# A change to a kernel

A Trainium2 kernel in raw Bass. Each change is traced through the code before it is run; then its result is given, and at the end why.

## The inputs

From the reference program:

~~~python
kernel_name = 'mk_pixart_seq_d4_seqx_r8_c75a26'
~~~

The reference program's inputs, by name, type and shape:

~~~text
x: float32 [16, 256, 128]
ctx_1024: float32 [16, 1601, 128]
cond_1024: float32 [16, 128]
L0_xcond_Wq: float32 [128, 128]
L0_xcond_bq: float32 [128]
L0_xcond_Wkv: float32 [128, 256]
L0_xcond_bkv: float32 [256]
L0_xcond_Wp: float32 [128, 128]
L0_xcond_bp: float32 [128]
L0_xcond_Wss_q: float32 [128, 256]
L0_xcond_bss_q: float32 [256]
L0_xcond_Wss_kv: float32 [128, 256]
L0_xcond_bss_kv: float32 [256]
L1_xcond_adaln_w: float32 [128, 768]
L1_xcond_adaln_b: float32 [768]
L1_xcond_qkv_w: float32 [128, 384]
L1_xcond_qkv_b: float32 [384]
L1_xcond_sa_proj_w: float32 [128, 128]
L1_xcond_sa_proj_b: float32 [128]
L1_xcond_q_w: float32 [128, 128]
L1_xcond_q_b: float32 [128]
L1_xcond_kv_w: float32 [128, 256]
L1_xcond_kv_b: float32 [256]
L1_xcond_ca_proj_w: float32 [128, 128]
L1_xcond_ca_proj_b: float32 [128]
L1_xcond_fc1_w: float32 [128, 512]
L1_xcond_fc1_b: float32 [512]
L1_xcond_fc2_w: float32 [512, 128]
L1_xcond_fc2_b: float32 [128]
L2_xcond_W_mod: float32 [128, 768]
L2_xcond_b_mod: float32 [768]
L2_xcond_W_qkv: float32 [128, 384]
L2_xcond_b_qkv: float32 [384]
L2_xcond_W_proj: float32 [128, 128]
L2_xcond_b_proj: float32 [128]
L2_xcond_W_qc: float32 [128, 128]
L2_xcond_b_qc: float32 [128]
L2_xcond_W_kvc: float32 [128, 256]
L2_xcond_b_kvc: float32 [256]
L2_xcond_W_cproj: float32 [128, 128]
L2_xcond_b_cproj: float32 [128]
L2_xcond_W_mlp1: float32 [128, 512]
L2_xcond_b_mlp1: float32 [512]
L2_xcond_W_mlp2: float32 [512, 128]
L2_xcond_b_mlp2: float32 [128]
L3_xcond_ln_gamma: float32 [128]
L3_xcond_ln_beta: float32 [128]
L3_xcond_Wq: float32 [128, 128]
L3_xcond_Wk: float32 [128, 128]
L3_xcond_Wv: float32 [128, 128]
L3_xcond_router_W: float32 [384, 3]
L3_xcond_router_b: float32 [3]
L3_xcond_e_w1: float32 [3, 384, 256]
L3_xcond_e_b1: float32 [3, 256]
L3_xcond_e_w2: float32 [3, 256, 128]
L3_xcond_e_b2: float32 [3, 128]
L3_xcond_gate_w1: float32 [384, 128]
L3_xcond_gate_b1: float32 [128]
L3_xcond_gate_w2: float32 [128, 128]
L3_xcond_gate_b2: float32 [128]
L3_xcond_out_w: float32 [128, 128]
L3_xcond_out_b: float32 [128]
~~~

## The kernel

This version passes the check below. Parts that the changes do not touch are left out, as marked.

~~~python
import numpy as np
import concourse.bass as bass
from concourse import mybir
from contextlib import ExitStack
B, N, D = 16, 256, 128
S = 1601
H, HD = 16, 8
G = 4
NG = H // G
R9 = 9 * HD
MR = 96
SCALE = float(HD) ** -0.5
MLPW = 4 * D
RH = 2 * D
E3 = 3
FULL = S // 128
LAST = S - FULL * 128
LN_EXP = "natural_log_exp_and_others"
CHUNKS = [(0, 401), (401, 400), (801, 400), (1201, 400)]
CROSS_TILES = [128] * FULL + [LAST]
# ... lines 21 to 32 left out
    cols, at = {}, 0
# ... lines 34 to 42 left out
    last, at3 = {}, 0
# ... lines 44 to 46 left out
        last[name] = (at3, n)
        at3 += n
    return cols, at, last, at3
COLS, NW, COLS3, NW3 = _columns()
SPLIT3 = COLS3["wq"][0]
NWM = NMOD * D + NMOD + B
class Count:
    def __init__(self, start, per, batches):
        self.start, self.per, self.batches = dict(start), per, batches
    def at(self, name, b, k):
        return self.start.get(name, 0) + b * self.per[name] + k
    def after(self):
        return {n: self.start.get(n, 0) + self.batches * p for n, p in self.per.items()}
class Phase:
    def __init__(self, name, start, before):
        self.name, self.before = name, before
# ... lines 63 to 65 left out
        self.nt = len(self.tiles)
# ... lines 67 to 95 left out
    def after(self):
        return self.c.after()
    def maximum_at(self, slot):
        t, n = slot
        spread = max(n - 2, 1)
# ... lines 101 to 117 left out
        self.ph, self.b, self.prev, self.nxt, self.misc = ph, b, prev, nxt, misc
# ... lines 119 to 141 left out
    last = B - 1
# ... lines 143 to 155 left out
class MlpPhase:
    def __init__(self, name, start):
        self.name = name
        self.mod, self.gate = ((8, 7), 9) if name == "m1" else ((14, 13), 15)
        self.c = Count(start, dict(
            mlp_mean=1, mlp_centered=1, mlp_squared=1, mlp_var=1, mlp_log=1, mlp_rstd=1, mlp_unit=1, mlp_normed=1,
            mlp_hidden=4, mlp_act=4, mlp_out=1, mlp_gated=1, stream_done=1), B // 2)
    def after(self):
        return self.c.after()
# ... lines 165 to 179 stand in the diff
    ds = bass.ds
    start = dict(probs_full=2, pv_done=2, heads_copied=2, mlp_centered=1, mlp_gated=1)
    start["misc_full"] = 0
# ... lines 183 to 185 left out
        before = plan[-1] if plan and isinstance(plan[-1], Phase) else None
        plan.append(Phase(name, start, before) if name in ATT else
                    MlpPhase(name, start) if name in MLP else LastPhase(start))
# ... lines 189 to 191 left out
    for k, ph in enumerate(plan):
# ... lines 193 to 195 left out
        ph.misc_after = misc
# ... lines 197 to 199 left out
    with ctx:
        def sb(name, shape, dt):
            return ctx.enter_context(nc.sbuf_tensor(name, shape, dt))
        sems = {}
        def sem(name):
            if name not in sems:
                sems[name] = ctx.enter_context(nc.semaphore(name))
            return sems[name]
        def wait(eng, name, n):
            if not (isinstance(n, int) and n <= 0):
                eng.wait_ge(sem(name), n)
        X = sb("X", [D, B * N], f32)
        W = sb("W", [128, NW], f32)
# ... lines 213 to 217 left out
        P = [sb("P%d" % k, [128, G * N], f32) for k in range(2)]
# ... lines 219 to 223 left out
        REST = sb("REST", [D, N + S], f32)
        RS = [sb("RS%d" % g, [128, N], f32) for g in range(NG)]
        ON = [sb("ON%d" % g, [128, N], f32) for g in range(NG)]
        REC = sb("REC", [128, N], f32)
        RDN = sb("RDN", [128, 2 * H], f32)
        RDX = sb("RDX", [128, 2 * NG * 128], f32)
        BPT = sb("BPT", [D, len(ATT)], f32)
        XU = sb("XU", [D, N], f32)
        XC = sb("XC", [D, 2 * N], f32)
        SQ = sb("SQ", [D, 2 * N], f32)
        LG = sb("LG", [D, 2 * N], f32)
        RSTD = sb("RSTD", [D, 2 * N], f32)
        XN = sb("XN", [D, 2 * N], f32)
        XM = sb("XM", [D, 2 * N], f32)
# ... lines 238 to 240 left out
        KVM = sb("KVM", [D, 2], f32)
        CR = sb("CR", [128, len(CROSS_TILES)], f32)
        CO = sb("CO", [128, len(CROSS_TILES)], f32)
        MX = sb("MX", [128, 2 * G, len(CHUNKS)], f32)
        NMF = sb("NMF", [128, 2 * G], f32)
        NMB = [sb("NMB%d" % k, [128, 2 * G, 2], bf16) for k in range(2)]
        XMA = sb("XMA", [D, B * N], f32)
        HM = [P[k][:, r * 2 * N:(r + 1) * 2 * N] for k in range(2) for r in range(2)]
        IDB = sb("IDB", [128, 128], bf16)
        bank = [ctx.enter_context(nc.psum_tensor("bank%d" % k, [128, 512], f32)) for k in range(8)]
        SC, OB, MB, MISC = bank[0:2], bank[2:4], bank[4:7], bank[7]
# ... lines 252 to 254 left out
        def w(name, k=0, n=None):
            at, width = COLS[name]
            return W[:, at + k:at + (width if n is None else k + n)]
# ... lines 258 to 277 left out
        HID.append(T3[:, 0:2 * N])
        PB = T3[:, 2 * N:8 * N].rearrange("p (e q) -> p e q", e=E3)
        NX = T3[:, 8 * N:10 * N]
# ... lines 281 to 288 stand in the diff
        RA = sb("RA", [D, B * E3], f32)
        HGB = sb("HGB", [D, 1], f32)
        RD = sb("RD", [128, 2], f32)
        LT = sb("LT", [128, 5, 2 * E3], f32)
        COND = WM[:, NMOD * (D + 1):NWM]
        def w3c(name, k=0, n=None):
            at, width = COLS3[name]
            src, at = (W3A, at) if at < SPLIT3 else (W3B, at - SPLIT3)
            return src[:, at + k:at + (width if n is None else k + n)]
# ... lines 298 to 301 left out
                pe.wait_ge(sem("mlp_centered"), at("mlp_centered", i, 0))
                nc.tensor.matmul(bank[0][:, :], w("mean"), X[:, ds(i * 2 * N, 2 * N)], start=True, stop=True).then_inc(
                    sem("mlp_mean"), 1)
                pe.wait_ge(sem("mlp_squared"), at("mlp_squared", i, 1))
                nc.tensor.matmul(bank[1][:, :], w("mean"), SQ[:, :], start=True, stop=True).then_inc(sem("mlp_var"), 1)
# ... lines 307 to 310 left out
                        pe.wait_ge(sem("mlp_gated"), at("mlp_gated", i, 0))
# ... lines 312 to 318 left out
        def mlp_scalar(act, ph):
            at = ph.c.at
            with act.Fori(0, B // 2) as i:
                act.wait_ge(sem("mlp_centered"), at("mlp_centered", i, 1))
# ... lines 323 to 328 left out
            with act.Fori(0, B // 2) as i:
                for c in range(4):
                    act.wait_ge(sem("mlp_hidden"), at("mlp_hidden", i, c + 1))
                    nc.scalar.activation(HM[c], bank[2 + c][:, :], ACT.Gelu_apprx_tanh,
                                         bias=w(ph.name + "b1", c, 1)).then_inc(sem("mlp_act"), 1)
            nc.scalar.preload_act_table_set(LN_EXP)
        def mlp_vector(dve, ph):
# ... lines 336 to 339 left out
                    sem("mlp_centered"), 1)
# ... lines 341 to 349 left out
            with dve.Fori(0, B // 2) as i:
                dve.wait_ge(sem("mlp_out"), at("mlp_out", i, 1))
                for r in range(2):
                    last = nc.vector.tensor_scalar(XC[:, r * N:(r + 1) * N], bank[6][:, r * N:(r + 1) * N],
                                                   w(ph.name + "b2"), modcol(ph.gate, i * 2 + r), ALU.add, ALU.mult)
                last.then_inc(sem("mlp_gated"), 1)
                dve.wait_ge(sem("mlp_gated"), at("mlp_gated", i, 1))
# ... lines 357 to 384 stand in the diff
            stream_ready(pe, before(ph))
            pe.wait_ge(sem("last_weights"), 32)
            for u in range(7):
                for_anchor = w3c("ew1", (2 * E3 + u // 2) * 2 * D + (u % 2) * D, D) if u < 6 else w3c("gw1", 2 * D, D)
                nc.tensor.matmul(bank[0][:, u * B:(u + 1) * B], for_anchor, COND, start=True, stop=True)
            for b in range(B):
                last = nc.tensor.matmul(bank[1][:, b * E3:(b + 1) * E3], COND[:, b:b + 1].to_broadcast([D, 128]),
# ... lines 392 to 464 stand in the diff
                        last = nc.tensor.matmul(bank[u][:, :], wt, src[:, :], start=(k == 0), stop=(k == 1))
                    last.then_inc(sem("l_hidden"), 1)
                for e in range(E3):
                    pe.wait_ge(sem("l_silu"), at2("l_silu", i, 2 * e + 2))
                    for k in range(2):
                        last = nc.tensor.matmul(bank[(7, 0, 1)[e]][:, :], w3c("ew2", (2 * e + k) * D, D), HID[2 * e + k],
                                                start=(k == 0), stop=(k == 1))
                    last.then_inc(sem("l_expert"), 1)
                pe.wait_ge(sem("l_silu"), at2("l_silu", i, 7))
                nc.tensor.matmul(bank[3][:, :], w3c("gw2"), HID[6], start=True, stop=True).then_inc(sem("l_g2"), 1)
                pe.wait_ge(sem("l_routed"), at2("l_routed", i, 3))
# ... lines 476 to 513 stand in the diff
                        last = nc.scalar.activation(HID[u][:, r * N:(r + 1) * N], bank[u][:, r * N:(r + 1) * N],
                                                    ACT.Silu, bias=EAP[:, u, r:r + 1])
                    last.then_inc(sem("l_silu"), 1)
# ... lines 517 to 522 stand in the diff
            nc.vector.tensor_tensor(EA[:, 0:6 * B].rearrange("p (u b) -> p u b", b=B),
                                    bank[0][:, 0:6 * B].rearrange("p (u b) -> p u b", b=B),
                                    w3c("eb1").unsqueeze(2).to_broadcast([D, 6, B]), ALU.add)
            nc.vector.tensor_scalar(EA[:, 6 * B:7 * B], bank[0][:, 6 * B:7 * B], w3c("gb1"), None, ALU.add)
            nc.vector.tensor_tensor(RA[:, :].rearrange("p (b e) -> p b e", e=E3),
                                    bank[1][:, 0:B * E3].rearrange("p (b e) -> p b e", e=E3),
                                    w3c("rb").unsqueeze(1).to_broadcast([D, B, E3]), ALU.add)
# ... lines 530 to 600 stand in the diff
                    nc.vector.scalar_tensor_tensor(out=dst[:, :], in0=bank[(7, 0, 1)[e]][:, :], scalar=w3c("eb2", e, 1),
                                                   in1=PB[:, e, :], op0=ALU.add, op1=ALU.mult).then_inc(sem("l_w"), 1)
                dve.wait_ge(sem("l_w"), at2("l_w", i, 3))
                nc.vector.tensor_tensor(XC[:, :], XC[:, :], XM[:, :], ALU.add).then_inc(sem("l_routed"), 1)
                dve.wait_ge(sem("l_routed"), at2("l_routed", i, 1))
                nc.vector.tensor_tensor(XN[:, :], XN[:, :], XC[:, :], ALU.add).then_inc(sem("l_routed"), 2)
                dve.wait_ge(sem("l_tanh"), at2("l_tanh", i, 1))
                nc.vector.tensor_scalar(RSTD[:, :], LG[:, :], 0.5, 0.5, ALU.mult, ALU.add).then_inc(sem("l_gate"), 1)
                dve.wait_ge(sem("l_gate"), at2("l_gate", i, 1))
                dve.wait_ge(sem("l_out"), at2("l_out", i, 1))
                nc.vector.scalar_tensor_tensor(out=XC[:, :], in0=bank[4][:, :], scalar=w3c("ob"), in1=RSTD[:, :],
                                               op0=ALU.add, op1=ALU.mult).then_inc(sem("l_delta"), 1)
                dve.wait_ge(sem("l_delta"), at2("l_delta", i, 1))
# ... lines 614 to 619 stand in the diff
            sp.dma_start(WM[:, :], wmod).then_inc(sem("wmod_loaded"), 16)
            sp.dma_start(W[:, :], wmain).then_inc(sem("weights_loaded"), 16)
            sp.dma_start(X[:, :], xT).then_inc(sem("x_loaded"), 16)
# ... lines 623 to 675 left out
                sp.dma_start(outT, X[:, :]).then_inc(sem("out_stored"), 16)
                sp.wait_ge(sem("out_stored"), 16)
# ... lines 678 to 705 left out
                    last = nc.tensor.matmul(MISC[:, 0:N], w("mean"), xcols(b), start=True, stop=True)
                elif name == "var":
                    pe.wait_ge(sem("squared"), at("squared", b, 1))
                    last = nc.tensor.matmul(MISC[:, 0:N], w("mean"), SQ[:, 0:N], start=True, stop=True)
# ... lines 710 to 712 left out
                    last = nc.tensor.matmul(MISC[:, 0:N], w(ph.name + "wq"), XM[:, 0:N], start=True, stop=True)
# ... lines 714 to 719 left out
                        last = nc.tensor.transpose(MISC[:, k * 128:(k + 1) * 128], CN[:, t, :], w("ident"))
# ... lines 721 to 742 left out
                        last = nc.tensor.matmul(MISC[:, k * 128:(k + 1) * 128], RDX[:, c:c + 128], w("ident"),
                                                start=True, stop=True)
# ... lines 745 to 761 left out
            def maximum(ph, b, g, j):
                at = ph.c.at
                if j == 0:
                    pe.wait_ge(sem("packed_loaded%d" % g), at("packed_loaded%d" % g, b, 64))
                    wait(pe, "rows_done", at("rows_done", b, 2 * g))
                if j >= len(MB):
                    pe.wait_ge(sem("max_done"), at("max_done", b, g * ph.nm + j - len(MB) + 1))
                dst = MB[j % len(MB)]
                if ph.cross:
                    r, c = j // len(CHUNKS), j % len(CHUNKS)
                    h, qt, (c0, n) = r // 2, r % 2, CHUNKS[c]
                    last = nc.tensor.matmul(dst[:, 0:n], QP[g][0:MR, h * N + qt * 128:h * N + qt * 128 + 128],
                                            KP[g][0:MR, h * ph.nk + c0:h * ph.nk + c0 + n], start=True, stop=True)
                else:
                    for qt in range(2):
                        last = nc.tensor.matmul(dst[:, qt * N:(qt + 1) * N],
                                                QP[g][0:MR, j * N + qt * 128:j * N + qt * 128 + 128],
                                                KP[g][0:MR, j * ph.nk:(j + 1) * ph.nk], start=True, stop=True)
                last.then_inc(sem("max_full"), 1)
# ... lines 781 to 847 left out
        def _(act):
            act.wait_ge(sem("weights_loaded"), 16)
            nc.scalar.preload_act_table_set(LN_EXP)
            nc.scalar.activation(CL[:, 0:1], w("one"), ACT.Ln).then_inc(sem("act_ready"), 1)
# ... lines 852 to 907 left out
            def exponentials(ph, b, g, t, half):
# ... lines 909 to 912 left out
                nc.scalar.activation(P[v % 2][0:kt, half * 2 * N:(half + 1) * 2 * N], SC[half][0:kt, :], ACT.Exp,
                                     scale=SCALE).then_inc(sem("probs_full"), 1)
# ... lines 915 to 924 left out
            def element(el):
                ph, b = el.ph, el.b
                for g in range(NG):
                    ahead = (ph, b, g + 1) if g + 1 < NG else (*el.nxt, 0) if el.nxt else None
# ... lines 929 to 963 left out
        def _(dve):
# ... lines 965 to 975 left out
            for g in range(NG):
                last = nc.vector.memset(KP[g][MR:MR + 2, :], 1.0)
# ... lines 978 to 984 stand in the diff
            dve.wait_ge(sem("cond_step"), 1)
            nc.vector.reciprocal(CND[:, 0:B], CND[:, B:2 * B]).then_inc(sem("cond_step"), 1)
            dve.wait_ge(sem("cond_step"), 2)
            nc.vector.tensor_tensor(CND[:, 2 * B:3 * B], CND[:, 0:B], WM[:, NMOD * (D + 1):NWM], ALU.mult).then_inc(
                sem("cond_done"), 1)
            dve.wait_ge(sem("weights_loaded"), 16)
            nc.vector.tensor_copy(IDB[:, :], w("ident"))
# ... lines 992 to 1069 left out
            def maximum(ph, b, g, j):
                at = ph.c.at
                dve.wait_ge(sem("max_full"), at("max_full", b, g * ph.nm + j + 1))
                src = MB[j % len(MB)]
                if ph.cross:
                    r, c = j // len(CHUNKS), j % len(CHUNKS)
                    nc.vector.tensor_reduce(MX[:, r, c:c + 1], src[:, 0:CHUNKS[c][1]], AX.X, ALU.max).then_inc(
                        sem("max_done"), 1)
                else:
                    nc.vector.tensor_reduce(MX[:, 2 * j:2 * j + 2, 0], src[:, :].rearrange("p (t k) -> p t k", t=2),
                                            AX.X, ALU.max).then_inc(sem("max_done"), 1)
            def shifts(ph, b, g):
                at = ph.c.at
                dve.wait_ge(sem("max_done"), at("max_done", b, (g + 1) * ph.nm))
                parts = MX[:, :, :] if ph.cross else MX[:, :, 0:1]
                nc.vector.tensor_reduce(NMF[:, :], parts, AX.X, ALU.max, negate=True).then_inc(sem("shift_step"), 1)
                dve.wait_ge(sem("shift_step"), at("shift_step", b, 2 * g + 1))
                nc.vector.tensor_copy(NMB[g % 2][:, :, 0], NMF[:, :]).then_inc(sem("shift_step"), 1)
                dve.wait_ge(sem("shift_step"), at("shift_step", b, 2 * g + 2))
                nc.vector.tensor_tensor(NMB[g % 2][:, :, 1], NMF[:, :], NMB[g % 2][:, :, 0], ALU.subtract).then_inc(
                    sem("shift_ready"), 1)
# ... lines 1091 to 1200 left out
    def row(v):
        return np.broadcast_to(v, (D, v.size))
# ... lines 1203 to 1211 left out
        main.update({n + "wq": dh(wq), n + "wk": dh(wk), n + "wv": wv, n + "wp": strips(wp), n + "bv": strips(bv[:, None]),
                     n + "bq": col(dh(bq)), n + "bk": col(dh(bk)), n + "bp": col(bp)})
# ... lines 1214 to 1220 left out
    for n, wq, bq, wkv, bkv, wp, bp in (
            ("c1", l1["q_w"], l1["q_b"], l1["kv_w"], l1["kv_b"], l1["ca_proj_w"], l1["ca_proj_b"]),
            ("c2", l2["W_qc"], l2["b_qc"], l2["W_kvc"], l2["b_kvc"], l2["W_cproj"], l2["b_cproj"])):
# ... lines 1224 to 1229 left out
    last = {"wq": l3["Wq"], "wkT": l3["Wk"].T, "wv": l3["Wv"],
            "rw": l3["router_W"].reshape(3, D, E3).transpose(1, 0, 2),
            "ew1": l3["e_w1"].reshape((E3,) + thirds + (2, D)).transpose(2, 1, 0, 3, 4),
            "ew2": l3["e_w2"].reshape(E3, 2, D, D).transpose(2, 0, 1, 3),
            "gw1": l3["gate_w1"].reshape(thirds + (D,)).transpose(1, 0, 2), "gw2": l3["gate_w2"],
            "ow": l3["out_w"], "gamma": col(l3["ln_gamma"]), "beta": col(l3["ln_beta"]), "rb": row(l3["router_b"]),
# ... lines 1236 to 1260 left out
~~~

## The check

Each version is built for the chip and then run in the instruction-level simulator with its race detector on. The run must end, and the outputs must be finite and agree with the reference within bounds. A version can fail by a data race, a semaphore race, a deadlock, NaN or inf, wrong values, a read of memory that it has not written, or a refusal by the build. The simulator fills memory that was never written with NaN and refuses most reads of bytes that still belong to an earlier tile.

## Change 1, to the kernel above

~~~diff
--- before.py
+++ after.py
@@ -165,15 +165,30 @@
 class LastPhase:
     def __init__(self, start):
         self.start = dict(start)
-        one = dict.fromkeys("""l_mean l_centered l_squared l_var l_log l_rstd l_unit l_normed l_q l_qf l_k l_qk
-            l_shift l_shift_high l_shift_low l_rows l_rowed l_sum l_recip l_spread l_spreaded
-            l_weighed l_ev l_evidence l_logits l_logit l_lmax l_lsub l_lexp l_lsum l_lrec l_prob l_pb""".split(), 1)
+        norms = dict.fromkeys("""l_mean l_centered l_squared l_var l_log l_rstd l_unit l_normed l_q l_qf l_k
+            l_qk""".split(), 1)
+        self.c0 = Count(dict(l_centered=1), norms, B // 2)
+        one = dict.fromkeys("""l_query l_shift l_shift_high l_shift_low l_rows l_rowed l_heads l_sum l_recip l_spread
+            l_weighed l_ev l_evidence l_logits l_logit l_lmax l_lsub l_lexp l_lsum l_lrec l_prob""".split(), 1)
         nt = len(CROSS_TILES)
-        one.update(l_max=2 * len(CHUNKS), l_maxed=2 * len(CHUNKS), l_scores=nt, l_probs=nt, l_pv=nt, l_acc=nt, l_pbc=2)
+        one.update(l_max=2 * len(CHUNKS), l_maxed=2 * len(CHUNKS), l_scores=nt, l_probs=nt, l_pv=nt, l_acc=nt, l_pb=2,
+                   l_pbc=2)
         self.c = Count({}, one, B)
-        two = dict.fromkeys("""l_g2 l_tanh l_gate l_out l_delta l_stream""".split(), 1)
+        two = dict.fromkeys("""l_biases l_g2 l_tanh l_gate l_out l_delta l_stream""".split(), 1)
         two.update(l_hidden=7, l_silu=7, l_expert=3, l_w=3, l_routed=3)
         self.c2 = Count({}, two, B // 2)
+        self.tail = dict(sum=1, spread=3, ev=5, logits=7, pb0=10, pb1=12)
+        self.maxima = {4 + j: j for j in range(2 * len(CHUNKS))}
+    def run(self, engine, step, experts):
+        step(0, 0, False, True)
+        step(1, 1, True, True)
+        with engine.Fori(1, B // 2 - 1) as i:
+            step(i * 2, 0, True, True)
+            experts(i + -1)
+            step(i * 2 + 1, 1, True, True)
+        step(B - 2, 0, True, True)
+        experts(B // 2 - 2)
+        step(B - 1, 1, True, False)
 def build(nc, xT, ctxN, ctxT, wmod, wmain, w3, outT, phases):
     f32, bf16 = mybir.dt.float32, mybir.dt.bfloat16
     ALU, ACT, AX = mybir.AluOpType, mybir.ActivationFunctionType, mybir.AxisListType
@@ -281,8 +296,11 @@
         EV = T3[:, 10 * N:12 * N]
         CTX_N = [CN, VN]
         CTX_T = [CT[:, :], KSF[:, :].bitcast(f32)]
-        ACC = SQ[:, 0:N]
-        ROW = sb("ROW", [2, N], bf16)
+        ACC = [SQ[:, r * N:(r + 1) * N] for r in range(2)]
+        QKS = [REST[:, r * N:(r + 1) * N] for r in range(2)]
+        OBS = REST[:, 2 * N:3 * N]
+        QKA = W[:, COLS["a0wq"][0]:COLS["a0wq"][0] + B * N]
+        ROW = [sb("ROW%d" % r, [2, N], bf16) for r in range(2)]
         ONE2 = sb("ONE2", [2, 128], bf16)
         EA = sb("EA", [D, 7 * B], f32)
         EAP = sb("EAP", [D, 7, 2], f32)
@@ -357,28 +375,35 @@
                 nc.vector.tensor_tensor(X[:, ds(i * 2 * N, 2 * N)], X[:, ds(i * 2 * N, 2 * N)], XC[:, :],
                                         ALU.add).then_inc(sem("stream_done"), 1)
                 dve.wait_ge(sem("stream_done"), at("stream_done", i, 1))
+        def last_pair(i):
+            return isinstance(i, int) and i == B // 2 - 1
         def last_sync(sp, ph):
             at, at2 = ph.c.at, ph.c2.at
             def load(b, r):
+                sp.dma_start(CTX_T[r][:, 0:S], ctxT[ds(b, 1)].rearrange("o d s -> (o d) s")).then_inc(
+                    sem("l_ctxT%d" % r), 16)
                 sp.dma_start(CTX_N[r][:, 0:FULL, :], ctxN[ds(b, 1), 0:FULL * 128, :].rearrange(
                     "o (t p) d -> (o p) t d", p=128)).then_inc(sem("l_ctx%d" % r), 16)
                 sp.dma_start(CTX_N[r][0:LAST, FULL, :], ctxN[ds(b, 1), FULL * 128:S, :].rearrange(
                     "o p d -> (o p) d")).then_inc(sem("l_ctx%d" % r), 16)
-                sp.dma_start(CTX_T[r][:, 0:S], ctxT[ds(b, 1)].rearrange("o d s -> (o d) s")).then_inc(
-                    sem("l_ctx%d" % r), 16)
+            def store(i):
+                sp.wait_ge(sem("l_stream"), at2("l_stream", i, 1))
+                sp.dma_start(outT[:, ds(i * 2 * N, 2 * N)], X[:, ds(i * 2 * N, 2 * N)]).then_inc(
+                    sem("out_stored"), 16)
             c2 = [p for p in plan if isinstance(p, Phase)][-1]
             stream_ready(sp, c2)
             for r in range(2):
                 load(r, r)
-            with sp.Fori(0, B // 2 - 1) as i:
+            for r in range(2):
+                sp.wait_ge(sem("l_pv"), at("l_pv", r, len(CROSS_TILES)))
+                load(2 + r, r)
+            with sp.Fori(1, B // 2 - 1) as i:
                 for r in range(2):
-                    sp.wait_ge(sem("l_weighed"), at("l_weighed", i * 2 + r, 1))
+                    sp.wait_ge(sem("l_pv"), at("l_pv", i * 2 + r, len(CROSS_TILES)))
                     load(i * 2 + (2 + r), r)
-                sp.wait_ge(sem("l_stream"), at2("l_stream", i, 1))
-                sp.dma_start(outT[:, ds(i * 2 * N, 2 * N)], X[:, ds(i * 2 * N, 2 * N)]).then_inc(
-                    sem("out_stored"), 16)
-            sp.wait_ge(sem("l_stream"), B // 2)
-            sp.dma_start(outT[:, B * N - 2 * N:B * N], X[:, B * N - 2 * N:B * N]).then_inc(sem("out_stored"), 16)
+                store(i + -1)
+            store(B // 2 - 2)
+            store(B // 2 - 1)
             sp.wait_ge(sem("out_stored"), 16 * (B // 2))
         def last_tensor(pe, ph):
             at, at2 = ph.c.at, ph.c2.at
@@ -392,73 +417,103 @@
                                         w3c("rw", 6, 3), start=True, stop=True)
             last.then_inc(sem("l_anchor"), 1)
             pe.wait_ge(sem("l_anchored"), 1)
-            def attend(b, r):
-                kn, kT = CTX_N[r], CTX_T[r]
-                half = slice(r * N, (r + 1) * N)
-                def one(name, after, out, lhsT, rhs):
-                    pe.wait_ge(sem(after), at(after, b, 1))
-                    nc.tensor.matmul(out, lhsT, rhs, start=True, stop=True).then_inc(sem(name), 1)
-                nc.tensor.matmul(MISC[:, 0:N], w("mean"), X[:, ds(b * N, N)], start=True, stop=True).then_inc(
+            def norms(i):
+                at0 = ph.c0.at
+                pe.wait_ge(sem("l_centered"), at0("l_centered", i, 0))
+                nc.tensor.matmul(bank[0][:, :], w("mean"), X[:, ds(i * 2 * N, 2 * N)], start=True, stop=True).then_inc(
                     sem("l_mean"), 1)
-                one("l_var", "l_squared", SC[0][:, 0:N], w("mean"), SQ[:, 0:N])
-                one("l_q", "l_normed", MISC[:, 0:N], w3c("wq"), NX[:, half])
-                one("l_k", "l_qf", SC[0][:, 0:N], w3c("wkT"), XM[:, 0:N])
-                pe.wait_ge(sem("l_qk"), at("l_qk", b, 1))
-                pe.wait_ge(sem("l_ctx%d" % r), (b - r) * 24 + 48)
-                for j in range(2 * len(CHUNKS)):
-                    qt, (c0, n) = j // len(CHUNKS), CHUNKS[j % len(CHUNKS)]
-                    if j >= len(MB):
-                        pe.wait_ge(sem("l_maxed"), at("l_maxed", b, j - len(MB) + 1))
-                    nc.tensor.matmul(MB[j % 3][:, 0:n], XM[:, N + qt * 128:N + qt * 128 + 128], kT[:, c0:c0 + n],
-                                     start=True, stop=True).then_inc(sem("l_max"), 1)
+                for name, after, k, lhsT, rhs in (
+                        ("l_var", "l_squared", 1, w("mean"), SQ[:, :]),
+                        ("l_q", "l_normed", 2, w3c("wq"), XMA[:, ds(i * 2 * N, 2 * N)]),
+                        ("l_k", "l_qf", 3, w3c("wkT"), XM[:, :])):
+                    pe.wait_ge(sem(after), at0(after, i, 1))
+                    nc.tensor.matmul(bank[k][:, :], lhsT, rhs, start=True, stop=True).then_inc(sem(name), 1)
+            def maximum(b, r, j):
+                if j == 0:
+                    pe.wait_ge(sem("l_query"), at("l_query", b, 1))
+                    pe.wait_ge(sem("l_ctxT%d" % r), (b - r) * 8 + 16)
+                    wait(pe, "l_rowed", at("l_rowed", b, 0))
+                else:
+                    wait(pe, "l_maxed", at("l_maxed", b, j - len(MB) + 1))
+                qt, (c0, n) = j // len(CHUNKS), CHUNKS[j % len(CHUNKS)]
+                nc.tensor.matmul(MB[j % 3][:, 0:n], QKS[r][:, qt * 128:(qt + 1) * 128], CTX_T[r][:, c0:c0 + n],
+                                 start=True, stop=True).then_inc(sem("l_max"), 1)
+            def rows(b, r):
                 pe.wait_ge(sem("l_shift_low"), at("l_shift_low", b, 1))
                 for qt in range(2):
-                    last = nc.tensor.matmul(MB[2][0:2, qt * 128:(qt + 1) * 128], NMB[0][:, qt, :], IDB[:, :],
+                    last = nc.tensor.matmul(MB[2][0:2, qt * 128:(qt + 1) * 128], NMB[r][:, qt, :], IDB[:, :],
                                             start=True, stop=True)
                 last.then_inc(sem("l_rows"), 1)
-                pe.wait_ge(sem("l_rowed"), at("l_rowed", b, 1))
+            def tail(b, r, t):
+                if t == ph.tail["sum"]:
+                    pe.wait_ge(sem("l_acc"), at("l_acc", b, len(CROSS_TILES)))
+                    wait(pe, "l_pbc", at("l_pbc", b, 0))
+                    for qt in range(2):
+                        last = nc.tensor.matmul(MISC[:, qt:qt + 1], ACC[r][:, qt * 128:(qt + 1) * 128], w("one"),
+                                                start=True, stop=True)
+                    last.then_inc(sem("l_sum"), 1)
+                elif t == ph.tail["spread"]:
+                    pe.wait_ge(sem("l_recip"), at("l_recip", b, 1))
+                    for qt in range(2):
+                        last = nc.tensor.matmul(MISC[:, qt * 128:(qt + 1) * 128],
+                                                RD[:, qt:qt + 1].to_broadcast([128, 128]), w("ident"), start=True,
+                                                stop=True)
+                    last.then_inc(sem("l_spread"), 1)
+                elif t == ph.tail["ev"]:
+                    pe.wait_ge(sem("l_weighed"), at("l_weighed", b, 1))
+                    nc.tensor.matmul(MISC[:, 0:N], w3c("wv"), XN[:, 0:N], start=True, stop=True).then_inc(
+                        sem("l_ev"), 1)
+                elif t == ph.tail["logits"]:
+                    pe.wait_ge(sem("l_evidence"), at("l_evidence", b, 1))
+                    for qt in range(2):
+                        q = slice(r * N + qt * 128, r * N + (qt + 1) * 128)
+                        nc.tensor.matmul(MISC[:, qt * E3:(qt + 1) * E3], NX[:, q], w3c("rw", 0, 3), start=True,
+                                         stop=False)
+                        last = nc.tensor.matmul(MISC[:, qt * E3:(qt + 1) * E3], EV[:, q], w3c("rw", 3, 3), start=False,
+                                                stop=True)
+                    last.then_inc(sem("l_logits"), 1)
+                elif t in (ph.tail["pb0"], ph.tail["pb1"]):
+                    second = t == ph.tail["pb1"]
+                    pe.wait_ge(sem("l_prob"), at("l_prob", b, 1))
+                    if second:
+                        pe.wait_ge(sem("l_pbc"), at("l_pbc", b, 1))
+                    for e in ((2,) if second else (0, 1)):
+                        for qt in range(2):
+                            c = (e % 2) * N + qt * 128
+                            last = nc.tensor.matmul(MISC[:, c:c + 128],
+                                                    LT[:, 4, qt * E3 + e:qt * E3 + e + 1].to_broadcast([128, 128]),
+                                                    w("ident"), start=True, stop=True)
+                    last.then_inc(sem("l_pb"), 1)
+            def step(b, r, prev, ahead):
+                kn, kT = CTX_N[r], CTX_T[r]
                 for t in range(len(CROSS_TILES) + 1):
+                    if t == 0:
+                        pe.wait_ge(sem("l_rowed"), at("l_rowed", b, 1))
+                        pe.wait_ge(sem("l_ctx%d" % r), (b - r) * 16 + 32)
                     if t < len(CROSS_TILES):
-                        kt = CROSS_TILES[t]
-                        if t >= 2:
-                            pe.wait_ge(sem("l_probs"), at("l_probs", b, t - 1))
-                        nc.tensor.matmul(SC[t % 2][0:kt, 0:N], kT[:, t * 128:t * 128 + kt], XM[:, N:2 * N],
-                                         start=True, stop=False)
-                        nc.tensor.matmul(SC[t % 2][0:kt, 0:N], ONE2[:, 0:kt], ROW[:, :], start=False,
+                        kt, v = CROSS_TILES[t], r * len(CROSS_TILES) + t
+                        wait(pe, "l_probs", at("l_probs", b, t - 1))
+                        nc.tensor.matmul(SC[v % 2][0:kt, 0:N], kT[:, t * 128:t * 128 + kt], QKS[r], start=True,
+                                         stop=False)
+                        nc.tensor.matmul(SC[v % 2][0:kt, 0:N], ONE2[:, 0:kt], ROW[r][:, :], start=False,
                                          stop=True).then_inc(sem("l_scores"), 1)
                     if t:
-                        kt = CROSS_TILES[t - 1]
+                        kt, v = CROSS_TILES[t - 1], r * len(CROSS_TILES) + t - 1
+                        if t == 1:
+                            wait(pe, "l_heads", at("l_heads", b, 0))
                         pe.wait_ge(sem("l_probs"), at("l_probs", b, t))
-                        nc.tensor.matmul(OB[0][:, 0:N], kn[0:kt, t - 1, :], P[(t - 1) % 2][0:kt, 0:N], start=(t == 1),
+                        nc.tensor.matmul(OB[0][:, 0:N], kn[0:kt, t - 1, :], P[v % 2][0:kt, 0:N], start=(t == 1),
                                          stop=(t == len(CROSS_TILES))).then_inc(sem("l_pv"), 1)
-                pe.wait_ge(sem("l_acc"), at("l_acc", b, len(CROSS_TILES)))
-                for qt in range(2):
-                    last = nc.tensor.matmul(MB[0][:, qt:qt + 1], ACC[:, qt * 128:(qt + 1) * 128], w("one"), start=True,
-                                            stop=True)
-                last.then_inc(sem("l_sum"), 1)
-                pe.wait_ge(sem("l_recip"), at("l_recip", b, 1))
-                for qt in range(2):
-                    last = nc.tensor.matmul(MB[1][:, qt * 128:(qt + 1) * 128], RD[:, qt:qt + 1].to_broadcast([128, 128]),
-                                            w("ident"), start=True, stop=True)
-                last.then_inc(sem("l_spread"), 1)
-                one("l_ev", "l_weighed", MISC[:, 0:N], w3c("wv"), XN[:, 0:N])
-                pe.wait_ge(sem("l_evidence"), at("l_evidence", b, 1))
-                for qt in range(2):
-                    q = slice(r * N + qt * 128, r * N + (qt + 1) * 128)
-                    nc.tensor.matmul(MB[2][:, qt * E3:(qt + 1) * E3], NX[:, q], w3c("rw", 0, 3), start=True, stop=False)
-                    last = nc.tensor.matmul(MB[2][:, qt * E3:(qt + 1) * E3], EV[:, q], w3c("rw", 3, 3), start=False,
-                                            stop=True)
-                last.then_inc(sem("l_logits"), 1)
-                pe.wait_ge(sem("l_prob"), at("l_prob", b, 1))
-                for e in range(E3):
-                    for qt in range(2):
-                        c = (e % 2) * N + qt * 128
-                        last = nc.tensor.matmul(SC[e // 2][:, c:c + 128],
-                                                LT[:, 4, qt * E3 + e:qt * E3 + e + 1].to_broadcast([128, 128]),
-                                                w("ident"), start=True, stop=True)
-                last.then_inc(sem("l_pb"), 1)
-                pe.wait_ge(sem("l_pbc"), at("l_pbc", b, 2))
+                    if ahead and t in ph.maxima:
+                        maximum(b + 1, 1 - r, ph.maxima[t])
+                    if prev:
+                        tail(b - 1, 1 - r, t)
+                if ahead:
+                    rows(b + 1, 1 - r)
             def experts(i):
+                pe.wait_ge(sem("l_heads"), at("l_heads", i * 2, 2 if last_pair(i) else 3))
+                pe.wait_ge(sem("l_rowed"), at("l_rowed", i * 2, 2 if last_pair(i) else 4))
+                pe.wait_ge(sem("l_pbc"), at("l_pbc", i * 2, 4))
                 for u in range(7):
                     for k, src in ((0, NX), (1, EV)):
                         wt = w3c("ew1", (k * E3 + u // 2) * 2 * D + (u % 2) * D, D) if u < 6 else w3c("gw1", k * D, D)
@@ -476,38 +531,54 @@
                 nc.tensor.matmul(bank[4][:, :], w3c("ow"), XN[:, :], start=True, stop=True).then_inc(sem("l_out"), 1)
                 pe.wait_ge(sem("l_stream"), at2("l_stream", i, 1))
             with pe.Fori(0, B // 2) as i:
-                for r in range(2):
-                    attend(i * 2 + r, r)
-                experts(i)
+                norms(i)
+            for j in range(2 * len(CHUNKS)):
+                maximum(0, 0, j)
+            rows(0, 0)
+            ph.run(pe, step, experts)
+            for t in range(len(CROSS_TILES)):
+                tail(B - 1, 1, t)
+            experts(B // 2 - 1)
         def last_scalar(act, ph):
             at, at2 = ph.c.at, ph.c2.at
-            def attend(b, r):
+            def one(at, b, name, after, k, *args, **kw):
+                act.wait_ge(sem(after), at(after, b, k))
+                nc.scalar.activation(*args, **kw).then_inc(sem(name), 1)
+            def norms(i):
+                at0 = ph.c0.at
+                one(at0, i, "l_squared", "l_centered", 1, SQ[:, :], XC[:, :], ACT.Square)
+                one(at0, i, "l_log", "l_var", 1, LG[:, :], bank[1][:, :], ACT.Ln, bias=w("eps5"))
+                one(at0, i, "l_rstd", "l_log", 1, RSTD[:, :], LG[:, :], ACT.Exp, scale=-0.5)
+                one(at0, i, "l_qf", "l_q", 1, XM[:, :], bank[2][:, :], ACT.Copy)
+            def row(b, r):
+                one(at, b, "l_rowed", "l_rows", 1, ROW[r][:, :], MB[2][0:2, 0:N], ACT.Copy)
+            def tail(b, r, t):
                 half = slice(r * N, (r + 1) * N)
-                def one(name, after, k, *args, **kw):
-                    act.wait_ge(sem(after), at(after, b, k))
-                    nc.scalar.activation(*args, **kw).then_inc(sem(name), 1)
-                one("l_squared", "l_centered", 1, SQ[:, 0:N], XC[:, 0:N], ACT.Square)
-                one("l_log", "l_var", 1, LG[:, 0:N], SC[0][:, 0:N], ACT.Ln, bias=w("eps5"))
-                one("l_rstd", "l_log", 1, RSTD[:, 0:N], LG[:, 0:N], ACT.Exp, scale=-0.5)
-                one("l_qf", "l_q", 1, XM[:, 0:N], MISC[:, 0:N], ACT.Copy)
-                one("l_qk", "l_k", 1, XM[:, N:2 * N], SC[0][:, 0:N], ACT.Copy)
-                one("l_rowed", "l_rows", 1, ROW[:, :], MB[2][0:2, 0:N], ACT.Copy)
+                if t == ph.tail["ev"]:
+                    one(at, b, "l_evidence", "l_ev", 1, EV[:, half], MISC[:, 0:N], ACT.Copy)
+                elif t == ph.tail["logits"]:
+                    one(at, b, "l_lexp", "l_lsub", 1, LT[:, 2, :], LT[:, 1, :], ACT.Exp)
+                elif t == ph.tail["pb0"]:
+                    one(at, b, "l_pbc", "l_pb", 1, PB[:, 0:2, half], MISC[:, :].rearrange("p (e q) -> p e q", e=2),
+                        ACT.Copy)
+                elif t == ph.tail["pb1"]:
+                    one(at, b, "l_pbc", "l_pb", 2, PB[:, 2, half], MISC[:, 0:N], ACT.Copy)
+            def step(b, r, prev, ahead):
                 for t, kt in enumerate(CROSS_TILES):
-                    if t >= 2:
-                        act.wait_ge(sem("l_pv"), at("l_pv", b, t - 1))
-                        act.wait_ge(sem("l_acc"), at("l_acc", b, t - 1))
-                    one("l_probs", "l_scores", t + 1, P[t % 2][0:kt, 0:N], SC[t % 2][0:kt, 0:N], ACT.Exp,
+                    v = r * len(CROSS_TILES) + t
+                    wait(act, "l_pv", at("l_pv", b, t - 1))
+                    wait(act, "l_acc", at("l_acc", b, t - 1))
+                    one(at, b, "l_probs", "l_scores", t + 1, P[v % 2][0:kt, 0:N], SC[v % 2][0:kt, 0:N], ACT.Exp,
                         scale=float(D) ** -0.5)
-                one("l_spreaded", "l_spread", 1, REC[:, :], MB[1][:, 0:N], ACT.Copy)
-                one("l_evidence", "l_ev", 1, EV[:, half], MISC[:, 0:N], ACT.Copy)
-                one("l_lexp", "l_lsub", 1, LT[:, 2, :], LT[:, 1, :], ACT.Exp)
-                one("l_pbc", "l_pb", 1, PB[:, 0:2, half], SC[0][:, :].rearrange("p (e q) -> p e q", e=2), ACT.Copy)
-                one("l_pbc", "l_pb", 1, PB[:, 2, half], SC[1][:, 0:N], ACT.Copy)
-            with act.Fori(0, B // 2) as i:
-                nc.scalar.preload_act_table_set(LN_EXP)
-                for r in range(2):
-                    attend(i * 2 + r, r)
+                    if prev:
+                        tail(b - 1, 1 - r, t)
+                wait(act, "l_weighed", at("l_weighed", b, 0))
+                one(at, b, "l_heads", "l_pv", len(CROSS_TILES), OBS, OB[0][:, 0:N], ACT.Copy)
+                if ahead:
+                    row(b + 1, 1 - r)
+            def experts(i):
                 nc.scalar.preload_act_table(ACT.Silu)
+                act.wait_ge(sem("l_biases"), at2("l_biases", i, 1))
                 for u in range(7):
                     act.wait_ge(sem("l_hidden"), at2("l_hidden", i, u + 1))
                     for r in range(2):
@@ -517,6 +588,14 @@
                 act.wait_ge(sem("l_g2"), at2("l_g2", i, 1))
                 nc.scalar.activation(LG[:, :], bank[3][:, :], ACT.Tanh, bias=HGB[:, :], scale=0.5).then_inc(
                     sem("l_tanh"), 1)
+                nc.scalar.preload_act_table_set(LN_EXP)
+            with act.Fori(0, B // 2) as i:
+                norms(i)
+            row(0, 0)
+            ph.run(act, step, experts)
+            for t in range(len(CROSS_TILES)):
+                tail(B - 1, 1, t)
+            experts(B // 2 - 1)
         def last_vector(dve, ph):
             at, at2 = ph.c.at, ph.c2.at
             dve.wait_ge(sem("l_anchor"), 1)
@@ -530,71 +609,97 @@
             nc.vector.memset(ONE2[:, :], 1.0)
             nc.vector.tensor_scalar(HGB[:, :], w3c("gb2"), 0.5, None, ALU.mult).then_inc(sem("l_anchored"), 1)
             dve.wait_ge(sem("l_anchored"), 1)
-            def attend(b, r):
-                def after(name, k=1):
-                    dve.wait_ge(sem(name), at(name, b, k))
-                half = slice(r * N, (r + 1) * N)
+            def norms(i):
+                def after(name):
+                    dve.wait_ge(sem(name), ph.c0.at(name, i, 1))
                 after("l_mean")
-                nc.vector.tensor_tensor(XC[:, 0:N], X[:, ds(b * N, N)], MISC[:, 0:N], ALU.subtract).then_inc(
+                nc.vector.tensor_tensor(XC[:, :], X[:, ds(i * 2 * N, 2 * N)], bank[0][:, :], ALU.subtract).then_inc(
                     sem("l_centered"), 1)
                 after("l_rstd")
-                nc.vector.tensor_tensor(XN[:, 0:N], XC[:, 0:N], RSTD[:, 0:N], ALU.mult).then_inc(sem("l_unit"), 1)
+                nc.vector.tensor_tensor(XN[:, :], XC[:, :], RSTD[:, :], ALU.mult).then_inc(sem("l_unit"), 1)
                 after("l_unit")
-                nc.vector.tensor_scalar(NX[:, half], XN[:, 0:N], w3c("gamma"), w3c("beta"), ALU.mult,
+                nc.vector.tensor_scalar(XMA[:, ds(i * 2 * N, 2 * N)], XN[:, :], w3c("gamma"), w3c("beta"), ALU.mult,
                                         ALU.add).then_inc(sem("l_normed"), 1)
-                for j in range(2 * len(CHUNKS)):
-                    qt, c = j // len(CHUNKS), j % len(CHUNKS)
-                    after("l_max", j + 1)
-                    nc.vector.tensor_reduce(MX[:, qt, c:c + 1], MB[j % 3][:, 0:CHUNKS[c][1]], AX.X, ALU.max).then_inc(
-                        sem("l_maxed"), 1)
-                after("l_maxed", 2 * len(CHUNKS))
+                after("l_k")
+                nc.vector.tensor_scalar(QKA[:, ds(i * 2 * N, 2 * N)], bank[3][:, :], 1.0, None, ALU.mult).then_inc(
+                    sem("l_qk"), 1)
+                after("l_normed")
+            def after_b(b, name, k=1):
+                dve.wait_ge(sem(name), at(name, b, k))
+            def query(b, r):
+                nc.vector.tensor_scalar(QKS[r], QKA[:, ds(b * N, N)], 1.0, None, ALU.mult).then_inc(sem("l_query"), 1)
+            def maximum(b, r, j):
+                qt, c = j // len(CHUNKS), j % len(CHUNKS)
+                after_b(b, "l_max", j + 1)
+                nc.vector.tensor_reduce(MX[:, qt, c:c + 1], MB[j % 3][:, 0:CHUNKS[c][1]], AX.X, ALU.max).then_inc(
+                    sem("l_maxed"), 1)
+            def shifts(b, r):
+                after_b(b, "l_maxed", 2 * len(CHUNKS))
                 nc.vector.tensor_reduce(NMF[:, 0:2], MX[:, 0:2, :], AX.X, ALU.max, negate=True).then_inc(
                     sem("l_shift"), 1)
-                after("l_shift")
-                nc.vector.tensor_copy(NMB[0][:, 0:2, 0], NMF[:, 0:2]).then_inc(sem("l_shift_high"), 1)
-                after("l_shift_high")
-                nc.vector.tensor_tensor(NMB[0][:, 0:2, 1], NMF[:, 0:2], NMB[0][:, 0:2, 0], ALU.subtract).then_inc(
+                after_b(b, "l_shift")
+                nc.vector.tensor_copy(NMB[r][:, 0:2, 0], NMF[:, 0:2]).then_inc(sem("l_shift_high"), 1)
+                after_b(b, "l_shift_high")
+                nc.vector.tensor_tensor(NMB[r][:, 0:2, 1], NMF[:, 0:2], NMB[r][:, 0:2, 0], ALU.subtract).then_inc(
                     sem("l_shift_low"), 1)
+            def tail(b, r, t):
+                def after(name, k=1):
+                    after_b(b, name, k)
+                if t == ph.tail["sum"]:
+                    after("l_sum")
+                    nc.vector.reciprocal(RD[:, :], MISC[:, 0:2]).then_inc(sem("l_recip"), 1)
+                    nc.vector.tensor_scalar(NX[:, r * N:(r + 1) * N], XMA[:, ds(b * N, N)], 1.0, None, ALU.mult)
+                elif t == ph.tail["spread"]:
+                    after("l_spread")
+                    nc.vector.tensor_tensor(XN[:, 0:N], OBS, MISC[:, 0:N], ALU.mult).then_inc(sem("l_weighed"), 1)
+                elif t == ph.tail["logits"]:
+                    after("l_logits")
+                    nc.vector.tensor_tensor(LT[:, 0, :].rearrange("p (t e) -> p t e", e=E3),
+                                            MISC[:, 0:2 * E3].rearrange("p (t e) -> p t e", e=E3),
+                                            RA[:, ds(b * E3, E3)].unsqueeze(1).to_broadcast([128, 2, E3]),
+                                            ALU.add).then_inc(sem("l_logit"), 1)
+                    after("l_logit")
+                    nc.vector.tensor_reduce(LT[:, 3, 0:2], LT[:, 0, :].rearrange("p (t e) -> p t e", e=E3), AX.X,
+                                            ALU.max).then_inc(sem("l_lmax"), 1)
+                    after("l_lmax")
+                    nc.vector.tensor_tensor(LT[:, 1, :].rearrange("p (t e) -> p t e", e=E3),
+                                            LT[:, 0, :].rearrange("p (t e) -> p t e", e=E3),
+                                            LT[:, 3, 0:2].unsqueeze(2).to_broadcast([128, 2, E3]),
+                                            ALU.subtract).then_inc(sem("l_lsub"), 1)
+                elif t == ph.tail["logits"] + 1:
+                    after("l_lexp")
+                    nc.vector.tensor_reduce(LT[:, 3, 2:4], LT[:, 2, :].rearrange("p (t e) -> p t e", e=E3), AX.X,
+                                            ALU.add).then_inc(sem("l_lsum"), 1)
+                    after("l_lsum")
+                    nc.vector.reciprocal(LT[:, 3, 4:6], LT[:, 3, 2:4]).then_inc(sem("l_lrec"), 1)
+                    after("l_lrec")
+                    nc.vector.tensor_tensor(LT[:, 4, :].rearrange("p (t e) -> p t e", e=E3),
+                                            LT[:, 2, :].rearrange("p (t e) -> p t e", e=E3),
+                                            LT[:, 3, 4:6].unsqueeze(2).to_broadcast([128, 2, E3]),
+                                            ALU.mult).then_inc(sem("l_prob"), 1)
+            def step(b, r, prev, ahead):
+                if ahead:
+                    if prev:
+                        after_b(b - 1, "l_pv", len(CROSS_TILES))
+                    query(b + 1, 1 - r)
                 for t, kt in enumerate(CROSS_TILES):
-                    after("l_probs", t + 1)
+                    v = r * len(CROSS_TILES) + t
+                    after_b(b, "l_probs", t + 1)
                     if t == 0:
-                        nc.vector.tensor_copy(ACC, P[0][:, 0:N]).then_inc(sem("l_acc"), 1)
+                        nc.vector.tensor_copy(ACC[r], P[v % 2][:, 0:N]).then_inc(sem("l_acc"), 1)
                     else:
-                        after("l_acc", t)
-                        nc.vector.tensor_tensor(ACC[0:kt, :], ACC[0:kt, :], P[t % 2][0:kt, 0:N], ALU.add).then_inc(
-                            sem("l_acc"), 1)
-                after("l_sum")
-                nc.vector.reciprocal(RD[:, :], MB[0][:, 0:2]).then_inc(sem("l_recip"), 1)
-                after("l_spreaded")
-                nc.vector.tensor_tensor(XN[:, 0:N], OB[0][:, 0:N], REC[:, :], ALU.mult).then_inc(sem("l_weighed"), 1)
-                after("l_logits")
-                nc.vector.tensor_tensor(LT[:, 0, :].rearrange("p (t e) -> p t e", e=E3),
-                                        MB[2][:, 0:2 * E3].rearrange("p (t e) -> p t e", e=E3),
-                                        RA[:, ds(b * E3, E3)].unsqueeze(1).to_broadcast([128, 2, E3]),
-                                        ALU.add).then_inc(sem("l_logit"), 1)
-                after("l_logit")
-                nc.vector.tensor_reduce(LT[:, 3, 0:2], LT[:, 0, :].rearrange("p (t e) -> p t e", e=E3), AX.X,
-                                        ALU.max).then_inc(sem("l_lmax"), 1)
-                after("l_lmax")
-                nc.vector.tensor_tensor(LT[:, 1, :].rearrange("p (t e) -> p t e", e=E3),
-                                        LT[:, 0, :].rearrange("p (t e) -> p t e", e=E3),
-                                        LT[:, 3, 0:2].unsqueeze(2).to_broadcast([128, 2, E3]),
-                                        ALU.subtract).then_inc(sem("l_lsub"), 1)
-                after("l_lexp")
-                nc.vector.tensor_reduce(LT[:, 3, 2:4], LT[:, 2, :].rearrange("p (t e) -> p t e", e=E3), AX.X,
-                                        ALU.add).then_inc(sem("l_lsum"), 1)
-                after("l_lsum")
-                nc.vector.reciprocal(LT[:, 3, 4:6], LT[:, 3, 2:4]).then_inc(sem("l_lrec"), 1)
-                after("l_lrec")
-                nc.vector.tensor_tensor(LT[:, 4, :].rearrange("p (t e) -> p t e", e=E3),
-                                        LT[:, 2, :].rearrange("p (t e) -> p t e", e=E3),
-                                        LT[:, 3, 4:6].unsqueeze(2).to_broadcast([128, 2, E3]),
-                                        ALU.mult).then_inc(sem("l_prob"), 1)
-            with dve.Fori(0, B // 2) as i:
+                        after_b(b, "l_acc", t)
+                        nc.vector.tensor_tensor(ACC[r][0:kt, :], ACC[r][0:kt, :], P[v % 2][0:kt, 0:N],
+                                                ALU.add).then_inc(sem("l_acc"), 1)
+                    if ahead and t in ph.maxima:
+                        maximum(b + 1, 1 - r, ph.maxima[t])
+                        if ph.maxima[t] == 2 * len(CHUNKS) - 1:
+                            shifts(b + 1, 1 - r)
+                    if prev:
+                        tail(b - 1, 1 - r, t)
+            def experts(i):
                 nc.vector.tensor_scalar(EAP[:, :, :], EA[:, :].rearrange("p (u b) -> p u b", b=B)[:, :, ds(i * 2, 2)],
-                                        1.0, None, ALU.mult)
-                for r in range(2):
-                    attend(i * 2 + r, r)
+                                        1.0, None, ALU.mult).then_inc(sem("l_biases"), 1)
                 for e in range(E3):
                     dve.wait_ge(sem("l_expert"), at2("l_expert", i, e + 1))
                     dst = XN if e == 0 else (XC, XM)[e - 1]
@@ -614,6 +719,17 @@
                 nc.vector.tensor_tensor(X[:, ds(i * 2 * N, 2 * N)], X[:, ds(i * 2 * N, 2 * N)], XC[:, :],
                                         ALU.add).then_inc(sem("l_stream"), 1)
                 dve.wait_ge(sem("l_stream"), at2("l_stream", i, 1))
+            with dve.Fori(0, B // 2) as i:
+                norms(i)
+            dve.wait_ge(sem("l_qk"), B // 2)
+            query(0, 0)
+            for j in range(2 * len(CHUNKS)):
+                maximum(0, 0, j)
+            shifts(0, 0)
+            ph.run(dve, step, experts)
+            for t in range(len(CROSS_TILES)):
+                tail(B - 1, 1, t)
+            experts(B // 2 - 1)
         block = ctx.enter_context(nc.Block())
         @block.sync
         def _(sp):
@@ -978,7 +1094,7 @@
             last.then_inc(sem("ones_set"), 1)
             for name in ("probs_full", "pv_done", "heads_copied"):
                 dve.sem_inc(sem(name), 2)
-            for name in ("mlp_centered", "mlp_gated"):
+            for name in ("mlp_centered", "mlp_gated", "l_centered"):
                 dve.sem_inc(sem(name), 1)
             dve.wait_ge(sem("cond_exp"), 1)
             nc.vector.tensor_scalar_add(CND[:, B:2 * B], CND[:, 0:B], 1.0).then_inc(sem("cond_step"), 1)
~~~

### Trace

1. Hunks in order.
- `LastPhase`: splits the counters into `c0` (norms per pair), `c` and `c2`; adds `tail`, `maxima` and `run`, which software-pipelines steps, tails and experts.
- Aliases: `ACC` becomes two halves of SQ; `QKS` and `OBS` lie in REST; `QKA` lies in W from `a0wq`; `ROW` is doubled.
- `last_sync`: separate `l_ctxT%d` and `l_ctx%d`, reloads gated by `l_pv`, stores one pair late.
- `last_tensor`: norms on banks 0 to 3, maxima on banks 4 to 6, tail on MISC (bank 7), pv on OB[0] (bank 2).
- `last_scalar`: `l_heads` copies OB[0] to OBS, MISC goes to EV and PB, P is chosen by `v % 2`.
- `last_vector`: norms to XMA and QKA, `query`, tail arithmetic, `l_biases`, epilogue.
- Start-up: one `sem_inc` on `l_centered`.

2. Norms. Does `l_centered` start consistently? `c0` starts at 1 and the Vector engine adds 1. Pair 0: PE waits 1, Scalar waits 2. Pair 1: PE waits 2, so bank 0 was already read by the subtract. Bank 1: PE waits `l_squared` of the new pair, which Scalar issues after `l_rstd`, itself waiting on `l_log`. Bank 2 is rewritten after PE waited on the earlier `l_qf`. Bank 3 is rewritten after `l_qf` of the next pair, downstream of a `l_normed` that follows the `l_qk` copy on Vector. The Trainium skill's VectorE page says an op does not start until the previous pipe empties, so that copy has left bank 3. `dve.wait_ge(sem("l_qk"), B // 2)` precedes the QKA reads. Closed.

3. QKA covers 4096 columns of W from `a0wq`. Column order is left out, as are the bodies that build HID and W3A/W3B. Whether a live constant lies there, or whether HID overlaps REST, is not settled by the printed lines.

4. Context loads. Batch 0 waits `l_ctx0` for 32 and batch 2 for 64; each load adds 32. `l_ctxT0` is waited for at 16, then 32. The reload waits `l_pv` at 13 for batch 0, 26 for batch 1, and 13(b+1) in general. Scores and maxima on that buffer precede the final pv on PE, whose matmuls complete in program order according to the skill's TensorE page. In the loop i=6 loads 14 and 15 and stores pair 5; pairs 6 and 7 follow. Total `out_stored` is 8 × 16. Closed.

5. SC and P parity. Batch 1 tile 0 has v=13: SC[1] and P[1], last used by v=11. The waits at 13−1=12 mean tiles 0 to 11 are finished, so v=11 is free. Batch 2 tile 0 has v=0 and the previous user of parity 0 is v=24; the wait of 25 covers it. ACC[1] for batch 3 is rewritten after `l_probs` of batch 3, hence after scores that PE issues after the batch 1 sum. Closed.

6. Maxima. Batch b waits `l_rowed` at b for j=0, which implies earlier reductions and the row copy are finished. j=3 waits for one reduction, that of MB[0]; j=7 waits for five, covering j=4 on MB[1]. Query for b+1 overwrites QKS[1-r] after `l_pv` of b−1. Closed.

7. Could the interleaving deadlock? Tail order: sum at 1, spread at 3, ev at 5, logits at 7, exponent sum at Vector 8, pb0 at 10, pb1 at 12. PE at t=5 needs tile 4 probabilities and `l_weighed` from Vector t=3; Scalar t=5 then needs `l_ev`. PE at t=7 needs `l_evidence`, Vector t=7 needs `l_logits`, and Scalar t=7 needs `l_lsub`. PE at t=10 needs `l_prob` from Vector t=8. pb1 waits the first `l_pbc`, given by Scalar at t=10. Each producer's trip is no later than its consumer's, with the final pv needing only Scalar tile 12, issued before its tail. No cycle appears.

8. Experts. For pair 0, after step 2, PE waits `l_heads` 3, `l_rowed` 4 and `l_pbc` 4: exactly produced. For pair 6: 15, 16, 28. For pair 7 `last_pair` gives 16, 16, 32. All are reachable. NX, EV and PB half 0 of the next pair are written only in the following step, after `l_stream`. `l_biases` orders EAP before the Silu reads. Closed.

9. OBS: who orders its write and read? Scalar writes it with `one(at, b, "l_heads", "l_pv", len(CROSS_TILES), OBS, OB[0][:, 0:N], ACT.Copy)`. Vector reads it with `nc.vector.tensor_tensor(XN[:, 0:N], OBS, MISC[:, 0:N], ALU.mult)`, after `after("l_spread")` alone. Overwriting is guarded: Scalar waits `l_weighed` at b.

The read depends on PE having seen `l_heads`. In a normal step b, PE at t=1 runs `wait(pe, "l_heads", at("l_heads", b, 0))`, which is b, so batch b−1 is copied. Spread is issued at t=3 and `l_spread` carries that order to Vector. For step 1 this is 1, for step 8 it is 8, for step 15 it is 15, covering batch 14. Those trips close.

10. The epilogue has batch 15 with no step 16. PE runs `for t in range(len(CROSS_TILES)): tail(B - 1, 1, t)`. At t=1 it waits `l_acc` at 208 and `l_pbc` at 30. At t=3 it waits `l_recip` at 16 and issues spread. None is `l_heads` at 16.

Does another wait imply it? `l_acc` 208 is a Vector increment whose Scalar ancestor is `l_probs` 208. `l_pbc` 30 comes from `tail(14, 0, 12)`. On Scalar both are issued before the batch 15 `l_heads` copy. `l_sum`, `l_recip` and `l_spread` pass only between PE and Vector. The `l_heads` wait of 16 stands in `experts(B // 2 - 1)`, after the tail has read OBS.

So Vector's read of REST columns 512 to 767 and Scalar's write of those columns for batch 15 are unordered. Scalar's copy needs the thirteenth pv and `l_weighed` 15; it may well finish earlier in time, but no semaphore establishes it. Engines synchronize only through semaphores according to the skill's architecture page.

11. Remaining epilogue places: EV waits `l_ev`, PB waits `l_pb` 31 and 32, and MISC is reused through `l_recip`, `l_weighed`, `l_evidence`, `l_prob` and `l_pbc`. These close. XN written for weighing is read after `l_weighed`.

12. The one fault found is the unordered OBS read for batch 15, present on every schedule as a missing order, even where timing makes the value right. The unseen aliases of step 3 rank below it. The forecast is a data race reported on OBS between the Scalar copy and the Vector multiply.

Verdict before the run: it fails with a data race (chance of passing: 8 in 100).

### Result

The version failed with a data race.

~~~text
RaceCondition: Single-core race (core 0)
READ(REST) without proper synchronization with prior op WRITE(REST) which is Activation instruction #8279, but this READ is only synchronized with Activation instructions through #8278.
Prior Instruction I-19247 : ACT Activation wait:S[l_pv]>=208 out=[dt.float32@REST_set+512:[[1857, 128], [1, 256]]] in=[dt.float32@bank2_set:[[512, 128], [1, 256]], 0, 1, 0] func=ActivationFunctionType.Copy  update:S[l_heads]++1
Current Instruction I-25014 : DVE TensorTensor wait:S[l_spread]>=16 out=[dt.float32@XN_set:[[512, 128], [1, 256]]] in=[dt.float32@REST_set+512:[[1857, 128], [1, 256]], dt.float32@bank7_set:[[512, 128], [1, 256]]] op=AluOpType.mult  update:S[l_weighed]++1
~~~

## Trying a fix

Steps 9, 10 and 12 found this: Activation #8279 is the `l_heads` copy into REST+512 (`OBS`), and I-25014 is the Vector multiply waiting only on `l_spread` 16. The reader must wait for its own batch's copy; a wait in the Vector tail serves every batch.

~~~diff
--- before.py
+++ after.py
@@ -651,4 +651,5 @@
                     nc.vector.tensor_scalar(NX[:, r * N:(r + 1) * N], XMA[:, ds(b * N, N)], 1.0, None, ALU.mult)
                 elif t == ph.tail["spread"]:
+                    after("l_heads")
                     after("l_spread")
                     nc.vector.tensor_tensor(XN[:, 0:N], OBS, MISC[:, 0:N], ALU.mult).then_inc(sem("l_weighed"), 1)
~~~

Vector now waits `l_heads` at b + 1, so batch 15 waits for 16 and the copy precedes the read. Scalar issues the copy after the thirteenth pv and `l_weighed` at b, neither needing this read, so no cycle arises. The next `l_heads` increment comes after this batch's `l_weighed`, hence after the wait. What remains is a later fault in the final experts or in the left-out `HID` aliases; a pass is likely. Chance of passing: 88 in 100.

The patched version passed the check.

The run confirms that `after("l_heads")` orders the `OBS` read, in the simulator only, since the patched version was not run on a chip. It cures the fault and gives up no part of the change; batches 0 to 14 already had this order through PE. A PE wait for `l_heads` at b + 1 before the spread matmuls would also supply the order, through `l_spread`.

## Why change 1 failed

The deciding rule is in the message and on the Trainium skill's architecture page: engines order only through semaphores, and unsynchronised access to the same memory is a real hazard. A chip could therefore read a stale `OBS`, although the sum, reciprocal and spread chain probably gives the copy time; not run. Before the change Vector read `OB[0]` directly, and PE issued the spread after the last pv, so there was no staging copy of `OB[0]` to order.

The trace in hindsight. The forecast was right, and steps 9 and 10 decided it: the `l_heads` wait reaches batch 14 at step 15, and the closing tail has no such wait for batch 15.

Step 2 is false where it says "an op does not start until the previous pipe empties": the VectorE page adds that an op that is not held starts earlier, and that the drain is no data-visibility fence. The bank 3 closing therefore lacked its reason; the passing run of the patched version found nothing there in the simulator.

Step 3 rested on left-out lines; the pass shows no fault from those aliases in the simulator only.

To carry over. When a pipelined loop's consumer gets its order indirectly, from a wait in the next iteration's producer code, check the peeled epilogue, where that iteration does not exist, for a wait that orders the consumer after the last copy, either on the copy's own semaphore or through a chain of others.
